# A change to a kernel

A Trainium2 kernel in raw Bass. Each change is traced through the code before it is run; then its result is given, and at the end why.

## The inputs

The reference program's inputs, by name, type and shape:

~~~text
L0_attn_a_x: float32 [8, 512, 128]
L0_attn_a_Wq: float32 [128, 128]
L0_attn_a_bq: float32 [128]
L0_attn_a_Wk: float32 [128, 128]
L0_attn_a_bk: float32 [128]
L0_attn_a_Wv: float32 [128, 128]
L0_attn_a_bv: float32 [128]
L0_attn_a_Wo: float32 [128, 128]
L0_attn_a_bo: float32 [128]
L0_attn_a_rel_emb: float32 [32, 16]
L0_attn_b_Wq: float32 [128, 128]
L0_attn_b_bq: float32 [128]
L0_attn_b_Wk: float32 [128, 128]
L0_attn_b_bk: float32 [128]
L0_attn_b_Wv: float32 [128, 128]
L0_attn_b_bv: float32 [128]
L0_attn_b_Wp: float32 [128, 128]
L0_attn_b_bp: float32 [128]
L0_ffn_gate_w: float32 [128, 8]
L0_ffn_gate_b: float32 [8]
L0_ffn_w1: float32 [8, 128, 512]
L0_ffn_b1: float32 [8, 512]
L0_ffn_w2: float32 [8, 512, 128]
L0_ffn_b2: float32 [8, 128]
L0_ffn_ws1: float32 [128, 512]
L0_ffn_bs1: float32 [512]
L0_ffn_ws2: float32 [512, 128]
L0_ffn_bs2: float32 [128]
~~~

## The kernel

This version passes the check below. Parts that the changes do not touch are left out, as marked.

~~~python
from contextlib import ExitStack
import concourse.bass as bass
from concourse import mybir
F32 = mybir.dt.float32
F32R = mybir.dt.float32r
BF16 = mybir.dt.bfloat16
F16 = mybir.dt.float16
ALU = mybir.AluOpType
ACT = mybir.ActivationFunctionType
AX = mybir.AxisListType
P = 128
NB, SEQ, D = 8, 512, 128
KB = SEQ // P
NBLK = NB * KB
H, HD = 16, 8
HH = H // 2
NGRP = H // 4
E, NE, HID = 8, 9, 512
HC = HID // P
# ... lines 20 to 23 left out
SCALE = float(HD) ** -0.5
PQ = [0, 0, 0, 1, 1, 2]
PK = [0, 1, 2, 0, 1, 0]
# ... lines 27 to 35 stand in the diff
ROWBANKS = [[(3, 0, 512)], [(2, 0, 384), (0, 384, 128)], [(1, 0, 256)]]
COLBANKS = [[(0, 0, 512)], [(1, 0, 384), (3, 384, 128)], [(2, 0, 256)]]
def settle(eng, passed):
# ... lines 39 to 51 stand in the diff
    block = ctx.enter_context(nc.Block())
    rows = x.rearrange("b (k p) d -> p (b k) d", p=P)
    @block.sync
    def _(sp):
# ... lines 56 to 58 left out
    def _(pool):
# ... lines 60 to 66 left out
class RelativeTables:
    COPIES = 16
    def __init__(self, nc, c, given, psum, room):
        self.nc = nc
        self.rel_emb, self.onehot, self.scratch = given
        self.keyhigh = c.sb("keyhigh", [P, H, NEAR], BF16)
        self.keylow = c.sb("keylow", [P, H, NEAR], F16)
        self.rowbias = c.sb("rowbias", [P, H, SEQ], BF16)
        self.rel, self.far = room[0][0:BUCKETS, 0:H], room[1][0:H, 2 * NV:2 * NV + 1]
        self.hot = room[0][0:BUCKETS, H:H + 2 * NV].rearrange("b (t n) -> b t n", t=2)
        self.vec = room[1][0:H, 0:2 * NV].rearrange("h (t n) -> h t n", t=2)
        self.parts = room[2][0:H, 0:3 * NV // 2].bitcast(BF16).rearrange("h (t n) -> h t n", t=3)
        self.up, self.down = psum
        names = "rel_loaded vec_full vec_chain vec_ready stored row_spread key_spread far_zeroed"
        self.s = {n: c.sem(n) for n in names.split()}
# ... lines 82 to 84 left out
    def store(self, sp):
        sp.wait_ge(self.s["vec_ready"], 1)
        dst = self.scratch.rearrange("t h c n -> h t c n")
        for t in range(3):
            sp.dma_start(dst[:, t], self.parts[:, t, :].unsqueeze(1).broadcast_to([H, self.COPIES, NV])).then_inc(
                self.s["stored"], 16)
        sp.wait_ge(self.s["stored"], 48)
# ... lines 92 to 97 left out
    def spread_rows(self, sp):
        self.spread(sp, 2, self.rowbias, 2 * P, 2 * P, "row_spread")
# ... lines 100 to 106 left out
        for t, bank in enumerate((self.up, self.down)):
            self.nc.tensor.matmul(bank[0:H, 0:NV], self.rel, self.hot[:, t, :], start=True,
                                  stop=True).then_inc(self.s["vec_full"], 1)
    def make_vectors(self, dve):
        nc, vec, parts, done = self.nc, self.vec, self.parts, [0]
        def link(ins):
            done[0] += 1
            ins.then_inc(self.s["vec_chain"], 1)
            dve.wait_ge(self.s["vec_chain"], done[0])
        dve.wait_ge(self.s["vec_full"], 2)
        link(nc.vector.tensor_copy(self.far, self.up[0:H, NV - 1:NV]))
        for t, bank in enumerate((self.up, self.down)):
# ... lines 119 to 121 left out
        link(nc.vector.memset(vec[:, 1, 2 * P:], MASK))
        nc.vector.tensor_copy(parts[:, 2, :], vec[:, 1, :])
        link(nc.vector.tensor_copy(parts[:, 0, :], vec[:, 0, :]))
# ... lines 125 to 130 stand in the diff
    def keys_ready(self, pe):
        pe.wait_ge(self.s["key_spread"], 32 * P // self.COPIES)
# ... lines 133 to 137 left out
class CausalTables:
    def __init__(self, nc, c):
        self.nc = nc
        self.keymask = c.sb("keymask", [P, P], BF16)
        self.rowmask = c.sb("rowmask", [P, SEQ], BF16)
# ... lines 143 to 149 stand in the diff
        nc.gpsimd.memset(self.rowmask[:], 0.0).then_inc(self.zeroed, 1)
        pool.wait_ge(self.zeroed, 2)
        nc.gpsimd.affine_select(out=self.keymask[:], in_=self.keymask[:], compare_op=ALU.is_ge, fill=MASK, base=0,
# ... lines 153 to 162 left out
def attention(nc, name, resid, ident, identb, half_power, passed, w, relative, scratch, maxima, zeros, loaded):
    with ExitStack() as ctx:
        c = Core(nc, ctx, name)
        scale = 1.0 if relative else SCALE
        qs = [c.sb(f"qs{i}", [P, H, SEQ], BF16) for i in range(2)]
        ks = [c.sb(f"ks{i}", [P, H, SEQ], BF16) for i in range(2)]
        wt = {n: c.sb(n, [P, D]) for n in ("wq", "wk", "wv", "wo")}
# ... lines 170 to 173 left out
        meanvar = c.sb("meanvar", [P, KB, 2])
        var_eps = c.sb("var_eps", [P, KB])
# ... lines 176 to 181 stand in the diff
        vaug = [c.sb(f"vaug{i}", [P, KB, H, 32]) for i in range(2)]
        rowmax = c.sb("rowmax", [P, H, KB])
        mrest = c.sb("mrest", [P, 2, KB, HH])
# ... lines 185 to 191 left out
        row_ps = [c.bank(f"row{i}") for i in range(3)]
        col_ps = [c.bank(f"col{i}") for i in range(3)]
        out_ps = c.bank("out")
# ... lines 195 to 202 stand in the diff
                 (5, "turn_ctx", 0, "cur"), (6, "turn_x", 0, "new2"), (7, "q", 0, "new2"), (8, "k", 0, "new2"),
                 (9, "turn_ctx", 1, "cur"), (10, "turn_max", 0, "new"), (11, "v", 0, "new"), (13, "turn_ctx", 2, "cur")]
        def valid(b, which):
            n = {"old": b - 1, "cur": b, "new": b + 1, "new2": b + 2}[which]
            return 0 <= n < NB
        EARLY = 6
        uses = {b: sorted((u[0] - EARLY * (b < 0 and u[3] == "new2"),) + u[1:] for u in SLOTS if valid(b, u[3]))
                for b in range(-2, NB + 1)}
        first_use, total = {}, 0
        for b in range(-2, NB + 1):
# ... lines 213 to 227 left out
        def earlier(like, base, what, arg):
            before = uses[like - 1]
            at = [n for n, u in enumerate(before) if u[1:3] == (what, arg)][0]
            return base - len(before) + at
        def number_of(like, base, what, arg):
            return base + [n for n, u in enumerate(uses[like]) if u[1:3] == (what, arg)][0]
# ... lines 234 to 236 left out
        def _(sp):
            tables.load(sp)
            for n in ("wq", "wk", "wv", "wo"):
                sp.dma_start(wt[n][:], w[n]).then_inc(s["w_loaded"], 16)
            sp.dma_start(bias_q[:], w["bq"].unsqueeze(1)).then_inc(s["w_loaded"], 16)
# ... lines 242 to 251 stand in the diff
                    for first, stride, count in runs:
                        of = scratch[par, which, first:first + (count if stride else 1), :, heads, :]
# ... lines 254 to 261 stand in the diff
                sp.wait_ge(s["m_stored"], stored)
                sp.dma_start(qs[par][MROW:MROW + 3, HH * half:HH * (half + 1), :],
                             maxima[half].rearrange("(a h) q -> a h q", a=3)).then_inc(s["m_loaded"], 16)
            def step(b, like, base):
# ... lines 266 to 273 stand in the diff
                        for which in range(2):
# ... lines 275 to 281 stand in the diff
                    if like == -2:
                        sp.dma_start(zeros, qs[0][0:3, 0:HH, :]).then_inc(s["zeros_stored"], 16)
# ... lines 284 to 296 stand in the diff
        def _(pool):
            def step(b, like, base):
                if 0 <= like + 2 < NB:
# ... lines 300 to 309 left out
                    for part in range(2):
                        pool.wait_ge(s["part_q"], m * 3 + part + 1)
                        src, dst = ((qk32, rest), (rest, qk32))[part]
# ... lines 313 to 321 left out
                    ins.then_inc(s["bias_added"], 1)
            run(pool, step)
        @block.tensor
        def _(pe):
# ... lines 326 to 332 stand in the diff
                    for blk, col, width in held:
                        ins = nc.tensor.matmul(row_ps[i][:, col:col + width], qs[par][:, h, P * blk:P * (blk + 1)],
                                               ks[par][:, h, 0:width], start=True, stop=True)
                    ins.then_inc(s["row_full"], 1)
# ... lines 337 to 363 left out
            def use(u, number, b, par):
                _, what, arg, which = u
                n = batch_of(b, which)
                npar = (par + {"old": 1, "cur": 0, "new": 1, "new2": 0}[which]) % 2
                if not (isinstance(number, int) and number == 0):
                    pe.wait_ge(s["work_read"], number)
                if what == "turn_x":
                    pe.wait_ge(s["xn_ready"], n + 1)
# ... lines 372 to 378 stand in the diff
                                               start=True, stop=True)
                elif what == "turn_max":
                    pe.wait_ge(s["m_split"], 2 * n + arg + 1)
# ... lines 382 to 393 left out
                elif what == "project":
                    for k in range(KB):
                        ins = nc.tensor.matmul(work[:, P * k:P * (k + 1)], ctxT[:, P * k:P * (k + 1)], wt["wo"][:],
                                               start=True, stop=True)
# ... lines 398 to 403 stand in the diff
                    if 0 <= like < NB:
# ... lines 405 to 409 left out
                    if h in (4, 8, 12) and 0 <= like < NB:
# ... lines 411 to 422 stand in the diff
                    if h % 4 == 0:
                        act.wait_ge(s["pv_done"], b * NGRP + h // 4 - 1)
                for i in range(3):
                    act.wait_ge(s["col_full"], b * (3 * H) + 3 * h + i + 1)
# ... lines 427 to 432 left out
            def read(u, number, b, par):
                _, what, arg, which = u
                n = batch_of(b, which)
                npar = (par + {"old": 1, "cur": 0, "new": 1, "new2": 0}[which]) % 2
                if what not in ("turn_x", "q", "k", "turn_max", "turn_out"):
# ... lines 438 to 443 stand in the diff
                elif what == "k":
                    ins = nc.scalar.activation(qk32[1][:], work[:], ACT.Identity, bias=bias_k[:])
                elif what == "turn_max":
                    if not (isinstance(n, int) and n == 0 and arg == 0):
                        act.wait_ge(s["m_stored"], n * 32 + 16 * arg)
                    ins = nc.scalar.copy(mT[:], work[0:3 * HH, :].bitcast(BF16)[:, 0:SEQ])
                else:
                    ins = nc.scalar.copy(ctxT[:], work[:])
                ins.then_inc(s["work_read"], 1)
            def round_part(b, like, base, h):
                for which, first in ((0, 7), (1, 8)):
                    part = h - first + EARLY * (like < 0)
                    if not 0 <= part < 3:
                        continue
                    m = b + 2
                    if part == 0:
                        act.wait_ge(s["work_read"], number_of(like, base, "qk"[which], 0) + 1)
# ... lines 461 to 481 left out
        def _(dve):
            def norm_stats(m):
                for k in range(KB):
                    ins = nc.vector.bn_stats(stats[:, k, :], resid[:, bass.ds(m * KB + k, 1), :].squeeze(1))
                ins.then_inc(s["ln_stats"], 1)
                dve.wait_ge(s["ln_stats"], m + 1)
                if not (isinstance(m, int) and m == 0):
                    dve.wait_ge(s["ln_rstd"], m)
                settle(dve, passed["dve"])
                for k in range(KB):
                    ins = nc.vector.bn_aggr(meanvar[:, k, :], stats[:, k, :])
                ins.then_inc(s["ln_mv"], 1)
# ... lines 494 to 515 left out
                nc.vector.tensor_scalar(mparts[:, :, 0, :], src, -1.0, None, ALU.mult).then_inc(s["m_chain"], 1)
# ... lines 517 to 520 left out
                nc.vector.tensor_copy(mparts[:, :, 1, :], mrest[:, 0]).then_inc(s["m_chain"], 1)
                dve.wait_ge(s["m_chain"], at + 3)
                nc.vector.tensor_tensor(mrest[:, 1], mrest[:, 0], mparts[:, :, 1, :], ALU.subtract).then_inc(s["m_chain"], 1)
                dve.wait_ge(s["m_chain"], at + 4)
                nc.vector.tensor_copy(mparts[:, :, 2, :], mrest[:, 1]).then_inc(s["m_split"], 1)
            def read(u, number, b, par):
                _, what, arg, which = u
                n = batch_of(b, which)
                npar = (par + {"old": 1, "cur": 0, "new": 1, "new2": 0}[which]) % 2
                if what == "turn_ctx":
                    dve.wait_ge(s["work_full"], number + 1)
                    turned = work[:].rearrange("p (x c) -> p x c", c=32)
                    count = n * NGRP + arg
                    nc.vector.reciprocal(rsum[:], turned[:, :, HD]).then_inc(s["r_ready"], 1)
                    dve.wait_ge(s["r_ready"], count + 1)
                    inv = rsum[:].rearrange("p (k t) -> p k t", t=4)
                    ins = nc.vector.tensor_tensor(ctxn[:, :, 4 * arg:4 * arg + 4, :],
# ... lines 538 to 543 stand in the diff
                    ins = nc.vector.tensor_tensor(vaug[npar][:, :, :, 0:HD],
                                                  work[:].rearrange("p (k h d) -> p k h d", h=H, d=HD), bias, ALU.add)
                    ins.then_inc(s["work_read"], 1)
# ... lines 547 to 552 left out
            def rest_of_k(m, part):
                if 0 <= part < 2:
                    dve.wait_ge(s["part_k"], m * 3 + part + 1)
                    src, dst = ((qk32, rest), (rest, qk32))[part]
                    nc.vector.tensor_tensor(dst[1][:], src[1][:], qkp[1][:, part], ALU.subtract).then_inc(s["rest_k"], 1)
            def prepare():
                tables.make_vectors(dve)
                for v in vaug:
                    nc.vector.memset(v[:, :, :, HD:32], 0.0).then_inc(s["v_set"], 1)
# ... lines 562 to 569 stand in the diff
                    if loaded:
# ... lines 571 to 584 stand in the diff
                    if h == 4 and 0 <= like and like + 2 < NB:
                        norm(b + 2)
                    for u, number in work_uses(like, base, h):
                        read(u, number, b, par)
                    if 0 <= like + 2 < NB:
                        rest_of_k(b + 2, h - 8 + EARLY * (like < 0))
                if like == -2:
                    prepare()
            run(dve, step)
def ffn(nc, name, resid, ident, identb, half_power, passed, w, out=None):
    with ExitStack() as ctx:
        c = Core(nc, ctx, name)
        xh, xl = c.sb("xh", [P, NBLK * P], F32R), c.sb("xl", [P, NBLK * P], F32R)
        acc = c.sb("acc", [P, NBLK * P])
        combT = c.sb("combT", [P, NBLK * P], BF16)
        pick = c.sb("pick", [P, E, P], BF16)
# ... lines 601 to 607 left out
        xnT = [c.sb(f"xnT{i}", [P, SEQ]) for i in range(2)]
        logit = c.sb("logit", [P, NBLK, E])
        tri = c.sb("tri", [P, E, E])
        want = c.sb("want", [P, E + 1])
        beats = c.sb("beats", [P, NBLK, E, E])
        less = c.sb("less", [P, KB, E, E])
        margin = c.sb("margin", [P, NBLK, E])
        top2 = c.sb("top2", [P, 2, NBLK, E])
        prod = c.sb("prod", [P, 2, NBLK, E])
        top = c.sb("top", [P, 2, NBLK])
        gap, ratio, wsum = (c.sb(n, [P, NBLK]) for n in ("gap", "ratio", "wsum"))
        share = c.sb("share", [P, 2, NBLK])
        comb, crest, crest2 = (c.sb(n, [P, NBLK, E]) for n in ("comb", "crest", "crest2"))
        cparts = c.sb("cparts", [P, NBLK, 3, E], BF16)
# ... lines 622 to 626 left out
        hh, hl = ([c.sb(f"{n}{i}", [P, HC, SEQ], F32R) for i in range(2)] for n in ("hh", "hl"))
# ... lines 628 to 630 left out
        out_ps = [c.bank(f"out{i}") for i in range(2)]
        weight_ps, turn_ps = c.bank("weight"), c.bank("turn")
# ... lines 633 to 639 stand in the diff
        LAST = NE - 1
        LAG = 3
        def run(eng, turn):
# ... lines 643 to 649 left out
            for b in range(NB):
# ... lines 651 to 656 stand in the diff
        def _(sp):
            def load(e, like):
# ... lines 659 to 681 left out
        def _(pool):
# ... lines 683 to 691 left out
            def rank(b):
                count = 4 * b
                def link(ins):
                    nonlocal count
                    count += 1
                    ins.then_inc(s["rank_chain"], 1)
                    pool.wait_ge(s["rank_chain"], count)
                pool.wait_ge(s["compared"], b + 1)
                ge = beats[:, blocks(b)]
                link(nc.gpsimd.tensor_tensor(ge, ge, tri[:].unsqueeze(1).broadcast_to([P, KB, E, E]), ALU.mult))
                link(nc.gpsimd.tensor_tensor(less[:], ge, ge.rearrange("p k e f -> p k f e"), ALU.subtract))
                for n in (4, 2):
                    link(nc.gpsimd.tensor_tensor(less[:, :, :, 0:n], less[:, :, :, 0:n], less[:, :, :, n:2 * n], ALU.add))
                nc.gpsimd.tensor_tensor(margin[:, blocks(b), :], less[:, :, :, 0], less[:, :, :, 1], ALU.add).then_inc(s["ranked"], 1)
                pool.wait_ge(s["ranked"], b + 1)
            def rank_constants():
                nc.gpsimd.memset(tri[:], 1.0).then_inc(s["zeroed"], 1)
                for n in range(E + 1):
                    nc.gpsimd.memset(want[:, n:n + 1], float(n + 1 - E))
                pool.wait_ge(s["zeroed"], 1)
                nc.gpsimd.affine_select(out=tri[:], in_=tri[:], compare_op=ALU.is_gt, fill=0.0, base=0,
                                        pattern=[[1, E], [-1, E]], channel_multiplier=0).then_inc(s["made"], 1)
                pool.wait_ge(s["made"], 1)
            def broadcast_constants():
                nc.gpsimd.memset(pick[:].bitcast(F32), 0.0).then_inc(s["zeroed"], 1)
                nc.gpsimd.memset(combT[:].bitcast(F32), 0.0).then_inc(s["zeroed"], 1)
                pool.wait_ge(s["zeroed"], 3)
                for part in range(3):
                    pool.wait_ge(s["made"], part + 1)
                    nc.gpsimd.affine_select(out=pick[:], in_=pick[:], compare_op=ALU.not_equal, fill=1.0, base=-E * part,
                                            pattern=[[-1, E], [0, P]], channel_multiplier=1).then_inc(s["made"], 1)
# ... lines 723 to 729 left out
                nc.gpsimd.tensor_copy(w2h[par][:], w2[par][:]).then_inc(s["w_high"], 1)
# ... lines 731 to 733 left out
                nc.gpsimd.tensor_tensor(w1l[par][:], w1[par][:], w1h[par][:].bitcast(F32), ALU.subtract).then_inc(s["w_split"], 1)
                nc.gpsimd.tensor_tensor(w2l[par][:], w2[par][:], w2h[par][:].bitcast(F32), ALU.subtract).then_inc(s["w_split"], 1)
            def turn(e, like, b):
# ... lines 737 to 741 left out
                if b == 1 and like + 1 < NE:
# ... lines 743 to 762 stand in the diff
            def turn_x(b):
# ... lines 764 to 769 left out
            def gate(b):
# ... lines 771 to 773 left out
                for k in range(KB):
# ... lines 775 to 791 stand in the diff
                    pe.wait_ge(s["w_split"], 2 * e + 1)
                if like == 0:
                    pe.wait_ge(s["xl_ready"], b + 1)
                for k in range(HC):
# ... lines 796 to 800 left out
                    nc.tensor.matmul(hid_ps[k][:], w1l[par][:, cols], xh[:, tokens(b)], start=False,
                                     stop=True).then_inc(s["hid_full"], 1)
# ... lines 803 to 808 stand in the diff
                                     start=True, stop=True).then_inc(s["weight_full"], 1)
                if b == 0:
                    pe.wait_ge(s["w_split"], 2 * e + 2)
# ... lines 812 to 820 left out
            def turn_back(b):
# ... lines 822 to 824 left out
                for k in range(KB):
                    n = b * KB + k
                    ins = nc.tensor.transpose(turn_ps[:, P * k:P * (k + 1)], acc[:, P * n:P * (n + 1)], ident[:])
# ... lines 828 to 835 stand in the diff
                    output(e - 1, like - 1, NB - 1)
                if like == 0 and b + 2 < NB:
# ... lines 838 to 843 stand in the diff
            pe.wait_ge(s["gate_loaded"], 64)
# ... lines 845 to 851 left out
        def _(act):
# ... lines 853 to 867 left out
            def rounded(like, b, t, k):
                if k == 0 and not (like == 0 and b < 2):
                    act.wait_ge(s["out_full"], t - 1)
                act.wait_ge(s["gelu_done"], t * HC + k + 1)
                nc.scalar.copy(hh[b % 2][:, k, :], hid[k][:]).then_inc(s["h_high"], 1)
# ... lines 873 to 878 stand in the diff
                    nc.scalar.activation(hid[k][:], hid_ps[k][:], ACT.Gelu,
                                         bias=b1[:, bass.ds(e, 1), k:k + 1].squeeze(1)).then_inc(s["gelu_done"], 1)
# ... lines 881 to 885 left out
                elif like > 0:
# ... lines 887 to 901 stand in the diff
            bring(0)
# ... lines 903 to 907 left out
        def _(dve):
            def norm_stats(b):
                for k in range(KB):
                    ins = nc.vector.bn_stats(stats[:, b % 2, k, :], resid[:, KB * b + k, :])
                ins.then_inc(s["ln_stats"], 1)
                dve.wait_ge(s["ln_stats"], b + 1)
                for k in range(KB):
                    ins = nc.vector.bn_aggr(meanvar[:, b % 2, k, :], stats[:, b % 2, k, :])
                ins.then_inc(s["ln_mv"], 1)
# ... lines 917 to 925 left out
            def logits(b):
# ... lines 927 to 931 left out
                nc.vector.tensor_tensor(beats[:, blocks(b)], mine.unsqueeze(2).broadcast_to([P, KB, E, E]),
                                        mine.unsqueeze(3).broadcast_to([P, KB, E, E]), ALU.is_ge).then_inc(s["compared"], 1)
            chained = [0]
            def link(ins):
# ... lines 936 to 962 stand in the diff
                dve.wait_ge(s["out_full"], t + 1)
                if like == 0:
                    nc.vector.tensor_scalar(acc[:, tokens(b)], out_ps[b % 2][:], bias, None, ALU.add).then_inc(s["combined"], 1)
# ... lines 966 to 968 left out
                    dve.wait_ge(s["added"], t - NB - 1)
# ... lines 970 to 982 stand in the diff
                                            ALU.subtract).then_inc(s["h_split"], 1)
# ... lines 984 to 987 left out
                if like == 0:
                    if b + 1 < NB:
                        logits(b + 1)
                    if b + 4 < NB:
# ... lines 992 to 999 stand in the diff
            norm_stats(1)
# ... lines 1001 to 1004 left out
                nc.vector.tensor_tensor(left[0][:], whole[0][:], part[0][:].bitcast(F32), ALU.subtract).then_inc(s["w_split"], 1)
# ... lines 1006 to 1014 left out
def hybrid(nc, x, a, m, f, rel_emb, onehot, out):
    nc.disable_value_cache = True
    with ExitStack() as ctx:
        resid = ctx.enter_context(nc.sbuf_tensor("resid", [P, NBLK, D], F32))
        ident = ctx.enter_context(nc.sbuf_tensor("ident", [P, P], F32))
        identb = ctx.enter_context(nc.sbuf_tensor("identb", [P, P], BF16))
        half_power = ctx.enter_context(nc.sbuf_tensor("half_power", [P, KB], F32))
        zeros = nc.dram_tensor("zeros", (3, HH, SEQ), BF16, kind="Internal").ap()
        scratch = nc.dram_tensor("qk_parts", (2, 2, 3, HD, H, SEQ), BF16, kind="Internal").ap()
# ... lines 1024 to 1042 left out
def kernel(**inputs):
# ... lines 1044 to 1048 left out
    def given(name, a):
        a = np.ascontiguousarray(a)
        arrays[f"in_{name}"] = a
        return nc.dram_tensor(f"in_{name}", a.shape, mybir.dt.from_np(a.dtype), kind="ExternalInput").ap()
# ... lines 1053 to 1075 left out
~~~

## The check

Each version is built for the chip and then run in the instruction-level simulator with its race detector on. The run must end, and the outputs must be finite and agree with the reference within bounds. A version can fail by a data race, a semaphore race, a deadlock, NaN or inf, wrong values, a read of memory that it has not written, or a refusal by the build. The simulator fills memory that was never written with NaN and refuses most reads of bytes that still belong to an earlier tile. The race detector takes semaphore waits and drains, with what follows from them, as order. Queue order serves between TensorE's matmuls and transposes, except in the row-tile case below; on another engine it does not order a compute instruction's write after an earlier compute instruction's read, whatever the distance. It also counts as data races, when nothing orders them, two engines on one PSUM bank and 32-partition quadrant, reads included; two matmuls from different row tiles of one tiling mode into one bank and quadrant; and two Pool instructions in which different Q7 cores both read or both write the same 16 partitions, the cores being counted from each operand's start partition. A wait on an engine's compute instruction covers its earlier compute instructions. Most reads of SBUF or PSUM bytes last written under another tensor's name are refused, padding included.

## Change 1, to the kernel above

~~~diff
--- before.py
+++ after.py
@@ -27,9 +27,11 @@
 NTERM = len(PQ)
 QRUNS = [(0, 0, 3), (1, 0, 2), (2, 0, 1)]
 KRUNS = [(0, 1, 3), (0, 1, 2), (0, 0, 1)]
+HALF_DMAS = len(QRUNS + KRUNS) + 1
 MROW = 96
 FAR = 113
 NEAR = P + FAR - 1
+TWO_ONES = float.fromhex("0x1.007f00p+0")
 NPB = 8
 PW = SEQ + (SEQ - P) + P + (SEQ - 2 * P)
 PCOL = {0: (0, 0), 1: (SEQ, P), 3: (2 * SEQ - P, 3 * P), 2: (2 * SEQ, 2 * P)}
@@ -39,13 +41,17 @@
     eng.sem_inc(passed, 1)
 class Core:
     def __init__(self, nc, ctx, prefix):
-        self.nc, self.ctx, self.prefix = nc, ctx, prefix
+        self.nc, self.ctx, self.prefix, self.sems = nc, ctx, prefix, []
+        ctx.callback(self.clear)
+    def clear(self):
+        self.nc.clear_and_free_semaphores(self.sems)
     def sb(self, name, shape, dt=F32):
         return self.ctx.enter_context(self.nc.sbuf_tensor(f"{self.prefix}_{name}", shape, dt))
     def bank(self, name, dt=F32):
         return self.ctx.enter_context(self.nc.psum_tensor(f"{self.prefix}_{name}_ps", [P, 2048 // (4 if dt == F32 else 2)], dt))
     def sem(self, name):
-        return self.ctx.enter_context(self.nc.semaphore(f"{self.prefix}_{name}"))
+        self.sems.append(self.nc.alloc_semaphore(f"{self.prefix}_{name}"))
+        return self.sems[-1]
 def load_constants(nc, ctx, x, resid, ident, identb, half_power, loaded):
     c = Core(nc, ctx, "init")
     zeroed, made = c.sem("zeroed"), c.sem("made")
@@ -125,6 +131,8 @@
         low = parts[:, 1, :].bitcast(F16)
         link(nc.vector.tensor_tensor(low, vec[:, 0, :], parts[:, 0, :], ALU.subtract))
         nc.vector.memset(low[:, 0:P - 1], 0.0).then_inc(self.s["vec_ready"], 1)
+    def banks_free(self, pe):
+        pe.wait_ge(self.s["vec_chain"], 2)
     def rows_ready(self, dve):
         dve.wait_ge(self.s["row_spread"], 16 * P // self.COPIES)
         dve.wait_ge(self.s["far_zeroed"], 1)
@@ -143,7 +151,7 @@
         self.zeroed, self.made = c.sem("mask_zeroed"), c.sem("mask_made")
     def load(self, sp):
         pass
-    store = spread_rows = spread_keys = look_up = make_vectors = load
+    store = spread_rows = spread_keys = look_up = make_vectors = banks_free = load
     def zero_far(self, pool):
         nc = self.nc
         nc.gpsimd.memset(self.keymask[:], 0.0).then_inc(self.zeroed, 1)
@@ -176,6 +184,8 @@
         rstd = c.sb("rstd", [P, KB])
         xn = c.sb("xn", [P, KB, D])
         xnT = [c.sb(f"xnT{i}", [P, SEQ]) for i in range(2)]
+        xh, xl = c.sb("xh", [P, SEQ], F32R), c.sb("xl", [P, SEQ], F32R)
+        wh, wl = ({n: c.sb(n + m, [P, D], F32R) for n in ("wq", "wk")} for m in "hl")
         qk32 = [c.sb(f"qk32_{i}", [P, SEQ]) for i in range(2)]
         rest = [c.sb(f"rest{i}", [P, SEQ]) for i in range(2)]
         qkp = [c.sb(f"qkp{i}", [P, 3, SEQ], BF16) for i in range(2)]
@@ -195,8 +205,8 @@
         work = c.bank("work")
         tables = RelativeTables(nc, c, relative, row_ps[0:2], prob) if relative else CausalTables(nc, c)
         names = ("w_loaded zeros_stored q_set k_set v_set bq_scaled ln_stats ln_mv ln_eps ln_rstd xn_ready part_q part_k rest_q rest_k "
-                 "scr_written half0_loaded half1_loaded row_full row_read m_chain m_split m_stored m_loaded col_full exp_done "
-                 " pv_done out_read work_full work_read r_ready bias_added").split()
+                 "scr_written half0_loaded0 half1_loaded0 half0_loaded1 half1_loaded1 row_full row_read m_chain m_split m_stored m_loaded col_full exp_done "
+                 " pv_done out_read work_full work_read r_ready bias_added w_high w_split xh_ready xl_ready").split()
         s = {n: c.sem(n) for n in names}
         block = ctx.enter_context(nc.Block())
         SLOTS = [(1, "turn_ctx", 3, "old"), (2, "turn_max", 1, "cur"), (3, "turn_out", 0, "old"), (4, "project", 0, "old"),
@@ -242,10 +252,7 @@
             sp.dma_start(bias_k[:], w["bk"].unsqueeze(1)).then_inc(s["w_loaded"], 16)
             sp.dma_start(bias_v[:], w["bv"].partition_broadcast(P)).then_inc(s["w_loaded"], 16)
             sp.dma_start(bias_o[:], w["bo"].partition_broadcast(P)).then_inc(s["w_loaded"], 16)
-            tables.store(sp)
-            tables.spread_rows(sp)
             def load_half(m, par, half):
-                sp.dma_start(qs[par][MROW:MROW + 3, HH * half:HH * (half + 1), :], zeros).then_inc(s[f"half{half}_loaded"], 16)
                 heads = slice(HH * half, HH * (half + 1))
                 for which, (dst, runs) in enumerate(((qs[par], QRUNS), (ks[par], KRUNS))):
                     t = 0
@@ -254,8 +261,10 @@
                         if not stride:
                             of = of.broadcast_to([count, HD, HH, SEQ])
                         of = of.rearrange("t d h n -> t d (h n)")
-                        sp.dma_start(dst[HD * t:HD * (t + count), heads, :], of).then_inc(s[f"half{half}_loaded"], 16)
+                        sp.dma_start(dst[HD * t:HD * (t + count), heads, :], of).then_inc(s[f"half{half}_loaded{par}"], 16)
                         t += count
+            def clear_max(par, half):
+                sp.dma_start(qs[par][MROW:MROW + 3, HH * half:HH * (half + 1), :], zeros).then_inc(s[f"half{half}_loaded{par}"], 16)
             def load_max(number, par, half, stored):
                 sp.wait_ge(s["work_read"], number + 1)
                 sp.dma_start(maxima[half], mT[:]).then_inc(s["m_stored"], 16)
@@ -266,8 +275,8 @@
                 par = like % 2
                 if 0 <= like < NB:
                     load_max(number_of(like, base, "turn_max", 1), par, 1, b * 32 + 32)
-                if 0 <= like + 1 < NB:
-                    load_max(number_of(like, base, "turn_max", 0), 1 - par, 0, b * 32 + 48)
+                    if like + 1 < NB:
+                        load_max(number_of(like, base, "turn_max", 0), 1 - par, 0, b * 32 + 48)
                 if 0 <= like + 2 < NB:
                     m = b + 2
                     for part in range(3):
@@ -275,7 +284,6 @@
                             sp.wait_ge(s[f"part_{'qk'[which]}"], m * 3 + part + 1)
                             sp.dma_start(scratch[par, which, part].rearrange("d h n -> h d n"),
                                          qkp[which][:, part]).then_inc(s["scr_written"], 16)
-                    sp.wait_ge(s["scr_written"], (m + 1) * 96)
                     if like < 0:
                         sp.wait_ge(s["q_set"], like + 3)
                         sp.wait_ge(s["k_set"], like + 3)
@@ -284,13 +292,20 @@
                         sp.wait_ge(s["zeros_stored"], 16)
                     if like >= 0:
                         sp.wait_ge(s["col_full"], b * (3 * H) + 3 * HH)
+                    clear_max(par, 0)
+                    sp.wait_ge(s["scr_written"], (m + 1) * 96)
                     load_half(m, par, 0)
-                if 0 <= like + 2 < NB:
+                    if like == -2:
+                        tables.store(sp)
+                        tables.spread_rows(sp)
                     if like >= 0:
                         sp.wait_ge(s["col_full"], b * (3 * H) + 3 * H)
-                    load_half(b + 2, par, 1)
+                    clear_max(par, 1)
+                    load_half(m, par, 1)
                 if like == -2:
                     tables.spread_keys(sp)
+                if like == -1:
+                    load_max(number_of(like, base, "turn_max", 0), 1 - par, 0, 16)
             run(sp, step)
             sp.wait_ge(s["w_loaded"], 128)
         @block.gpsimd
@@ -326,7 +341,7 @@
             pe.wait_ge(s["w_loaded"], 128)
             def rows(n, par, h):
                 if h % HH == 0:
-                    pe.wait_ge(s[f"half{h // HH}_loaded"], (n + 1) * ((len(QRUNS + KRUNS) + 1) * 16))
+                    pe.wait_ge(s[f"half{h // HH}_loaded{par}"], (n - par) * (HALF_DMAS * 8) + HALF_DMAS * 16)
                 for i, held in enumerate(ROWBANKS):
                     if not (isinstance(n, int) and n == 0 and h == 0):
                         pe.wait_ge(s["row_read"], n * (3 * H) + 3 * (h - 1) + i + 1)
@@ -372,7 +387,12 @@
                     for k in range(KB):
                         ins = nc.tensor.transpose(work[:, P * k:P * (k + 1)], xn[:, k, :], ident[:])
                 elif what in "qk":
-                    ins = nc.tensor.matmul(work[:], wt["w" + what][:], xnT[npar][:], start=True, stop=True)
+                    if what == "q":
+                        if isinstance(n, int) and n == 0:
+                            pe.wait_ge(s["w_split"], 2)
+                        pe.wait_ge(s["xl_ready"], n + 1)
+                    for m, (left, right) in enumerate(((wh, xh), (wh, xl), (wl, xh))):
+                        ins = nc.tensor.matmul(work[:], left["w" + what][:], right[:], start=(m == 0), stop=(m == 2))
                 elif what == "v":
                     for k in range(KB):
                         ins = nc.tensor.matmul(work[:, P * k:P * (k + 1)], xnT[npar][:, P * k:P * (k + 1)], wt["wv"][:],
@@ -398,6 +418,8 @@
                 ins.then_inc(s["work_full"], 1)
             def step(b, like, base):
                 par = like % 2
+                if like == -1:
+                    tables.banks_free(pe)
                 if like == 0:
                     tables.keys_ready(pe)
                 for h in range(H):
@@ -411,12 +433,14 @@
                         values(b, par, h // 4 - 1)
                     for u, number in work_uses(like, base, h):
                         use(u, number, b, par)
-                    if like == -2 and h == 0:
+                    if like == -2 and h == 2:
                         tables.look_up(pe)
             run(pe, step)
         @block.scalar
         def _(act):
             act.wait_ge(s["w_loaded"], 128)
+            for n in ("wq", "wk"):
+                nc.scalar.copy(wh[n][:], wt[n][:]).then_inc(s["w_high"], 1)
             act.wait_ge(s["bq_scaled"], 1)
             def probabilities(b, h):
                 if h >= NPB or not (isinstance(b, int) and b == 0):
@@ -438,6 +462,7 @@
                     return
                 act.wait_ge(s["work_full"], number + 1)
                 if what == "turn_x":
+                    nc.scalar.copy(xh[:], work[:]).then_inc(s["xh_ready"], 1)
                     ins = nc.scalar.copy(xnT[npar][:], work[:])
                 elif what == "q":
                     ins = nc.scalar.activation(qk32[0][:], work[:], ACT.Identity, bias=bias_qs[:], scale=scale)
@@ -538,6 +563,9 @@
                                                   turned.rearrange("p (k t) c -> p k t c", t=4)[:, :, :, 0:HD],
                                                   inv.unsqueeze(3).broadcast_to([P, KB, 4, HD]), ALU.mult)
                     ins.then_inc(s["work_read"], 1)
+                elif what == "turn_x":
+                    dve.wait_ge(s["work_read"], number + 1)
+                    nc.vector.tensor_tensor(xl[:], xnT[npar][:], xh[:].bitcast(F32), ALU.subtract).then_inc(s["xl_ready"], 1)
                 elif what == "v":
                     dve.wait_ge(s["work_full"], number + 1)
                     bias = bias_v[:].rearrange("p (h d) -> p h d", d=HD).unsqueeze(1).broadcast_to([P, KB, H, HD])
@@ -562,8 +590,7 @@
                 dve.wait_ge(s["v_set"], 2)
                 for v in vaug:
                     nc.vector.memset(v[:, :, :, HD:HD + 1], 1.0).then_inc(s["v_set"], 1)
-                nc.vector.memset(ks[1][:], 1.0).then_inc(s["k_set"], 1)
-            nc.vector.memset(ks[0][:], 1.0).then_inc(s["k_set"], 1)
+                nc.vector.memset(ks[1][:].bitcast(F32), TWO_ONES).then_inc(s["k_set"], 1)
             def step(b, like, base):
                 par = like % 2
                 if like < 0:
@@ -571,14 +598,21 @@
                         dve.wait_ge(loaded[like + 2], 16)
                     norm_stats(b + 2)
                     norm(b + 2)
-                if 0 <= like < NB:
+                if like == -2:
+                    dve.wait_ge(s["w_high"], 2)
+                    for n in ("wq", "wk"):
+                        nc.vector.tensor_tensor(wl[n][:], wt[n][:], wh[n][:].bitcast(F32), ALU.subtract).then_inc(s["w_split"], 1)
+                    nc.vector.memset(ks[0][:].bitcast(F32), TWO_ONES).then_inc(s["k_set"], 1)
+                if like == NB - 1:
                     split_max(b, 1, earlier(like, base, "turn_max", 0))
                 for h in range(H):
                     if like == -1 and h == 0:
                         tables.rows_ready(dve)
                     if 0 <= like + 1 < NB:
                         maxima(b + 1, h)
-                    if h == 9 and 0 <= like + 1 < NB:
+                    if h == 0 and 0 <= like < NB - 1:
+                        split_max(b, 1, earlier(like, base, "turn_max", 0))
+                    if h == 8 and 0 <= like + 1 < NB:
                         split_max(b + 1, 0, number_of(like, base, "turn_max", 1) if like >= 0 else None)
                     if h == 2 and 0 <= like and like + 2 < NB:
                         norm_stats(b + 2)
@@ -633,7 +667,7 @@
         logit_ps = weight_ps[:, 0:KB * E]
         names = ("gate_loaded w0_loaded w1_loaded w_high w_split  zeroed made ln_stats ln_mv ln_eps "
                  "ln_rstd xn_ready turned xnT_ready xh_ready xl_ready logit_full logit_read rank_chain ranked top_chain "
-                 "compared gap_ready ratio_ready parts_ready comb_full comb_read hid_full gelu_done h_high h_split out_full weight_full "
+                 "compared gap_ready ratio_ready parts_ready comb_read hid_full gelu_done h_high h_split out_full weight_full "
                  "weight_read combined added resid_added").split() + (["out_stored"] if out is not None else [])
         s = {n: c.sem(n) for n in names}
         block = ctx.enter_context(nc.Block())
@@ -651,6 +685,9 @@
                 turn(LAST, LAST, b)
         def tokens(b):
             return slice(SEQ * b, SEQ * (b + 1))
+        RATIOS = [(0, NB - 1), (1, 0)]
+        def halves(j):
+            return slice(NBLK // 2 * j, NBLK // 2 * (j + 1))
         def blocks(b):
             return slice(KB * b, KB * (b + 1))
         @block.sync
@@ -743,20 +780,20 @@
                     high(e + 1, like + 1)
                     low(e + 1, like + 1)
                 if like == 0:
-                    if b == 2:
-                        broadcast_constants()
-                    for n in ((), (), (), (0,), (1, 2), (3, 4), (5, 6), (7,))[b]:
-                        rank(n)
+                    if 3 <= b < 7:
+                        rank(2 * b - 6)
+                        rank(2 * b - 5)
                 else:
                     pool.wait_ge(s["combined"], e * NB + b + 1)
                     nc.gpsimd.tensor_tensor(acc[:, tokens(b)], acc[:, tokens(b)], scaled[b % 2][:], ALU.add).then_inc(s["added"], 1)
+            rank_constants()
             rstds(0)
             rstds(1)
             low_part(0)
             rstds(2)
             low_part(1)
             rstds(3)
-            rank_constants()
+            broadcast_constants()
             run(pool, turn)
         @block.tensor
         def _(pe):
@@ -775,17 +812,14 @@
                     ins = nc.tensor.matmul(logit_ps[:, E * k:E * (k + 1)], xnT[b % 2][:, P * k:P * (k + 1)], gate_w[:],
                                            start=True, stop=True)
                 ins.then_inc(s["logit_full"], 1)
-            def turn_comb():
-                pe.wait_ge(s["parts_ready"], 1)
-                for t in range(NBLK // 8):
-                    bank = (turn_ps, weight_ps)[t % 2]
-                    if t >= 2:
-                        pe.wait_ge(s["comb_read"], t - 1)
-                    for k in range(8):
-                        ins = nc.tensor.transpose(bank[0:3 * E, P // 2 * k:P // 2 * (k + 1)].bitcast(BF16),
-                                                  cparts[:, 8 * t + k].rearrange("p a e -> p (a e)"), identb[:])
-                    ins.then_inc(s["comb_full"], 1)
-                pe.wait_ge(s["comb_read"], NBLK // 8)
+            def turn_comb(n):
+                pe.wait_ge(s["parts_ready"], n // 2 + 1)
+                if n > 0:
+                    pe.wait_ge(s["comb_read"], n)
+                for k in range(8):
+                    ins = nc.tensor.transpose(turn_ps[0:3 * E, P // 2 * k:P // 2 * (k + 1)].bitcast(BF16),
+                                              cparts[:, 8 * n + k].rearrange("p a e -> p (a e)"), identb[:])
+                ins.then_inc(s["turned"], 1)
             def hidden(e, like, b):
                 par, t = like % 2, e * NB + b
                 if b == 0:
@@ -803,6 +837,8 @@
             def output(e, like, b):
                 par, t = like % 2, e * NB + b
                 if like > 0:
+                    if like == 1 and b % 2 == 0:
+                        pe.wait_ge(s["comb_read"], b // 2 + 1)
                     if not (like == 1 and b == 0):
                         pe.wait_ge(s["weight_read"], t - NB)
                     nc.tensor.matmul(weight_ps[:], pick[:, bass.ds(e - 1, 1), :].squeeze(1), combT[:, tokens(b)],
@@ -828,8 +864,6 @@
                 ins.then_inc(s["turned"], 1)
             def turn(e, like, b):
                 hidden(e, like, b)
-                if like == 1 and b == 1:
-                    turn_comb()
                 if b > 0:
                     output(e, like, b - 1)
                 elif like > 0:
@@ -838,6 +872,8 @@
                     turn_x(b + 2)
                 if like == 0 and b + 1 < NB:
                     gate(b + 1)
+                if like == 1 and b < NBLK // 8:
+                    turn_comb(b)
                 if like == LAST and b >= LAG:
                     turn_back(b - LAG)
             turn_x(0)
@@ -873,6 +909,10 @@
             def turn(e, like, b):
                 t = e * NB + b
                 for k in range(HC):
+                    if (like, b) in RATIOS and k == 2:
+                        half = RATIOS.index((like, b))
+                        act.wait_ge(s["gap_ready"], half + 1)
+                        nc.scalar.activation(ratio[:, halves(half)], gap[:, halves(half)], ACT.Exp).then_inc(s["ratio_ready"], 1)
                     act.wait_ge(s["hid_full"], t * HC + k + 1)
                     if not (like == 0 and b == 0):
                         act.wait_ge(s["h_split"], t * HC - HC + k + 1)
@@ -887,15 +927,11 @@
                     broadcast(e - 1, like - 1, NB - 1)
                 if like == 0 and b + 2 < NB:
                     bring(b + 2)
-                if like == 0 and b == NB - 1:
-                    act.wait_ge(s["gap_ready"], 1)
-                    nc.scalar.activation(ratio[:], gap[:], ACT.Exp).then_inc(s["ratio_ready"], 1)
-                if like == 1 and b == 0:
+                if like == 1 and b < NBLK // 8:
                     act.wait_ge(s["zeroed"], 3)
-                    for n in range(NBLK // 8):
-                        act.wait_ge(s["comb_full"], n + 1)
-                        nc.scalar.copy(combT[0:3 * E, 8 * P * n:8 * P * (n + 1)],
-                                       (turn_ps, weight_ps)[n % 2][0:3 * E, :].bitcast(BF16)).then_inc(s["comb_read"], 1)
+                    act.wait_ge(s["turned"], NB + b + 1)
+                    nc.scalar.copy(combT[0:3 * E, 8 * P * b:8 * P * (b + 1)],
+                                   turn_ps[0:3 * E, :].bitcast(BF16)).then_inc(s["comb_read"], 1)
             act.wait_ge(s["w0_loaded"], 32)
             nc.scalar.copy(w1h[0][:], w1[0][:]).then_inc(s["w_high"], 1)
             nc.scalar.copy(w2h[0][:], w2[0][:]).then_inc(s["w_high"], 1)
@@ -936,27 +972,32 @@
                 chained[0] += 1
                 ins.then_inc(s["top_chain"], 1)
                 dve.wait_ge(s["top_chain"], chained[0])
-            def top_gap():
-                dve.wait_ge(s["ranked"], NB)
+            HB = NBLK // 2
+            def top_gap(half):
+                at = halves(half)
+                dve.wait_ge(s["ranked"], NB // 2 * (half + 1))
                 for r in range(2):
-                    ins = nc.vector.tensor_tensor(top2[:, r], margin[:], want[:, r:r + E].unsqueeze(1).broadcast_to([P, NBLK, E]),
+                    ins = nc.vector.tensor_tensor(top2[:, r, at], margin[:, at], want[:, r:r + E].unsqueeze(1).broadcast_to([P, HB, E]),
                                                   ALU.is_equal)
                 link(ins)
-                link(nc.vector.tensor_tensor(prod[:], top2[:], logit[:].unsqueeze(1).broadcast_to([P, 2, NBLK, E]), ALU.mult))
-                link(nc.vector.tensor_reduce(top[:], prod[:], AX.X, ALU.add))
-                nc.vector.tensor_tensor(gap[:], top[:, 1], top[:, 0], ALU.subtract).then_inc(s["gap_ready"], 1)
-            def shares():
-                dve.wait_ge(s["ratio_ready"], 1)
-                link(nc.vector.tensor_scalar(wsum[:], ratio[:], 1.0, None, ALU.add))
-                link(nc.vector.reciprocal(share[:, 0], wsum[:]))
-                link(nc.vector.tensor_tensor(share[:, 1], ratio[:], share[:, 0], ALU.mult))
-                link(nc.vector.tensor_tensor(prod[:], top2[:], share[:].unsqueeze(3).broadcast_to([P, 2, NBLK, E]), ALU.mult))
-                link(nc.vector.tensor_tensor(comb[:], prod[:, 0], prod[:, 1], ALU.add))
-                link(nc.vector.tensor_copy(cparts[:, :, 0, :], comb[:]))
-                link(nc.vector.tensor_tensor(crest[:], comb[:], cparts[:, :, 0, :], ALU.subtract))
-                link(nc.vector.tensor_copy(cparts[:, :, 1, :], crest[:]))
-                link(nc.vector.tensor_tensor(crest2[:], crest[:], cparts[:, :, 1, :], ALU.subtract))
-                nc.vector.tensor_copy(cparts[:, :, 2, :], crest2[:]).then_inc(s["parts_ready"], 1)
+                link(nc.vector.tensor_tensor(prod[:, :, at], top2[:, :, at],
+                                             logit[:, at].unsqueeze(1).broadcast_to([P, 2, HB, E]), ALU.mult))
+                link(nc.vector.tensor_reduce(top[:, :, at], prod[:, :, at], AX.X, ALU.add))
+                nc.vector.tensor_tensor(gap[:, at], top[:, 1, at], top[:, 0, at], ALU.subtract).then_inc(s["gap_ready"], 1)
+            def shares(half):
+                at = halves(half)
+                dve.wait_ge(s["ratio_ready"], half + 1)
+                link(nc.vector.tensor_scalar(wsum[:, at], ratio[:, at], 1.0, None, ALU.add))
+                link(nc.vector.reciprocal(share[:, 0, at], wsum[:, at]))
+                link(nc.vector.tensor_tensor(share[:, 1, at], ratio[:, at], share[:, 0, at], ALU.mult))
+                link(nc.vector.tensor_tensor(prod[:, :, at], top2[:, :, at],
+                                             share[:, :, at].unsqueeze(3).broadcast_to([P, 2, HB, E]), ALU.mult))
+                link(nc.vector.tensor_tensor(comb[:, at], prod[:, 0, at], prod[:, 1, at], ALU.add))
+                link(nc.vector.tensor_copy(cparts[:, at, 0, :], comb[:, at]))
+                link(nc.vector.tensor_tensor(crest[:, at], comb[:, at], cparts[:, at, 0, :], ALU.subtract))
+                link(nc.vector.tensor_copy(cparts[:, at, 1, :], crest[:, at]))
+                link(nc.vector.tensor_tensor(crest2[:, at], crest[:, at], cparts[:, at, 1, :], ALU.subtract))
+                nc.vector.tensor_copy(cparts[:, at, 2, :], crest2[:, at]).then_inc(s["parts_ready"], 1)
             def combine(e, like, b):
                 t = e * NB + b
                 bias = b2[:, bass.ds(e, 1)]
@@ -970,13 +1011,11 @@
                 nc.vector.scalar_tensor_tensor(scaled[b % 2][:], out_ps[b % 2][:], bias, weight[b % 2][:], ALU.add,
                                                ALU.mult).then_inc(s["combined"], 1)
             def add_back(b):
-                dve.wait_ge(s["turned"], NB + b + 1)
+                dve.wait_ge(s["turned"], NB + NBLK // 8 + b + 1)
                 rows = resid[:, blocks(b), :].rearrange("p k d -> p (k d)")
                 nc.vector.tensor_tensor(rows, turn_ps[:], rows, ALU.add).then_inc(s["resid_added"], 1)
             def turn(e, like, b):
                 t = e * NB + b
-                if like == 1 and b == 0:
-                    shares()
                 for k in range(HC):
                     dve.wait_ge(s["h_high"], t * HC + k + 1)
                     nc.vector.tensor_tensor(hl[b % 2][:, k, :], hid[k][:], hh[b % 2][:, k, :].bitcast(F32),
@@ -992,8 +1031,10 @@
                         norm_stats(b + 4)
                     if b + 3 < NB:
                         norm(b + 3)
-                if like == 0 and b == NB - 1:
-                    top_gap()
+                if like == 0 and b >= NB - 2:
+                    top_gap(b - NB + 2)
+                if (like, b) in RATIOS:
+                    shares(RATIOS.index((like, b)))
                 if like == LAST and b >= LAG:
                     add_back(b - LAG)
             norm_stats(0)
~~~

### Trace

1. Diff, in order.
   - Constants HALF_DMAS and TWO_ONES.
   - Core now allocates its semaphores and clears them in a callback.
   - `banks_free` waits for vec_chain 2.
   - New SBUF xh, xl, wh, wl.
   - half loaded semaphores split by parity; w_high, w_split, xh_ready, xl_ready added.
   - SP: table store and row spread moved, clear_max split out of load_half, load_max for batch 0 moved to the end of like -1.
   - PE: new count for the half wait, three fp32r matmuls for q and k, look_up at h 2.
   - ACT: weight and xh copies.
   - DVE: xl, wl, both ks memsets, split_max positions.
   - ffn: comb_full dropped, ranks rescheduled, gap/ratio/shares in halves, turn_comb one bank at a time on `turned`.

2. TWO_ONES: 0x1.007f00 has the 23-bit mantissa 0x003F80, so its word is 0x3F803F80, two bf16 ones. The [P,H,512] bf16 tile becomes [P,H,256] fp32, and the memset fills every byte. The first k_set increment is for ks[0] at like -2, before the h loop; the second is for ks[1] in `prepare`. SP waits `like + 3`, which is 1 then 2. The order matches.

3. Callback: it is registered in `__init__`, before the block is entered, so ExitStack runs it after the block has exited. Could a DMA increment be outstanding at the clear? The half semaphores are awaited by PE, m_stored and w_loaded by SP, and row_spread and key_spread by DVE and PE. What the helper emits is not printed, and nothing printed argues against it.

4. Half counts: QRUNS + KRUNS is 6 runs, plus clear_max makes 7 DMAs, 112 per batch. PE waits `(n - par) * 56 + 112`: n=0 gives 112, n=1 gives 112, n=2 gives 224, n=7 gives 6*56+112 = 448 = 4*112. Could a later batch fill the count? Batch n+2 is issued after `col_full` of batch n, so PE has already passed the wait for n.

5. clear_max: it writes qs[par] rows 96 to 98 before the scr_written wait. For like >= 0, col_full at 3*HH covers the old readers of half 0, and 3*H those of half 1. The earlier load_max into those rows is covered too, since PE awaits m_loaded before its column work. The later load_max of batch m follows rows, maxima and the split, hence the half wait that includes clear_max. At like -2 zeros_stored is awaited first.

6. load_max: at like -1 the old target is -1*32+48 = 16, and the moved call uses 16. Does loading batch 1 first block it? That loading waits for part_q/part_k, q_set 2 and k_set 2, none of which needs m_loaded. For like 0 to 6 the call stays, and like 7 is excluded as before.

7. Table store: SP now loads half 0 of batch 0, then waits vec_ready. DVE makes vectors at the end of like -2, after PE's look_up at h 2; rest_of_k precedes it and needs only ACT rounds. No cycle. The parts live in prob tiles. ACT's first exp needs m_loaded for batch 0, which SP issues after `stored` 48, so the tiles are free.

8. Row banks: look_up fills row_ps 0 and 1, and rows(0) at like -1 no longer follows the store. `banks_free` waits vec_chain 2. Link 1 is the far copy. The loop over both banks is in lines 119 to 121, left out. If one link follows the loop, 2 covers both reads; if each bank has a link, the second read is open. The printed lines do not decide it.

9. xh and xl: ACT copies work to xh, then to xnT, and raises work_read. DVE waits `number + 1`, then subtracts. PE's q waits xl_ready n+1, which covers xh. Can the next turn_x overwrite xh under k's matmuls? ACT waits work_full for that transpose, and PE completes its matmuls in program order; the Trainium skill's TensorE page says MATMULs start and complete in program order. The DVE read of xh is covered because PE awaited xl_ready earlier. The three matmuls use start, none, stop in one bank. wl waits w_high 2, behind ACT's w_loaded 128, and w_split 2 guards PE.

10. Deadlock at h 6: DVE waits for ACT's turn_x after maxima(b+1, 6), with norm done at h 4. PE needs work_read and row_read already given. At like -2 the order is h 0, 1, 2, with the norm before it. This closes.

11. split_max: (b,1) now follows maxima(b+1,0), which writes head 0, while the split reads heads 8 to 15. PE needs it at h 2, and maxima 0 needs only rows(b+1,0). The half-0 split at h 8 has heads 0 to 7 done. The sequence, and so the m_chain count, is unchanged.

12. SBUF growth: xh and xl add 4 KiB, wh and wl 2 KiB. The attention total is large, but lines 185 to 191 are unseen, so the sum cannot be formed.

13. ffn ranks: at b=3 to 6 ranks 0,1; 2,3; 4,5; 6,7. compared 8 comes from DVE turn 6, so rank(7) can run. broadcast_constants precedes every rank, so zeroed is 1 then 3, and made goes 1 to 4. pick's selects reach PE through ranked, gap, ratio, shares and parts_ready.

14. Halves: top_gap(0) at turn 6 waits ranked 4; top_gap(1) at turn 7 waits 8. ACT at (0,7), k=2 waits gap_ready 1; at (1,0), k=2 it waits 2, given at DVE's end of (0,7). shares(0) there needs ratio_ready 1, already due; shares(1) at the end of (1,0) needs 2. All slices are 16 blocks and disjoint; chained writes into prod follow the linked reduce.

15. turn_comb: n=0,1 wait parts_ready 1; n=2,3 wait 2, given at the end of DVE (1,0). `turned` is 8 from turn_x, 9 to 12 from comb, so ACT's NB+b+1 fits and add_back's NB+4+b+1 fits. The transposes fill 24 partitions by 8*64 fp32 words, one bank, and combT receives 1024 columns, tokens 2n and 2n+1.

16. Weighing: no certain fault appears. The riskiest accesses are rows(0) on banks 0 and 1, held by `pe.wait_ge(self.s["vec_chain"], 2)`, and the xh overwrite, closed by ACT's work_full wait. The SBUF total and the hidden links remain as residual risk. The forecast is a pass.

Verdict before the run: it passes the check (chance of passing: 80 in 100).

### Result

The version failed with a semaphore race.

~~~text
SemaphoreRace: SP (I-84) increments semaphore 104:a_rel_loaded from 0 to 16 but is not ordered after Pool (I-80), which cleared it: on hardware the increment may land before that and be discarded.
~~~

## Trying a fix

The message says that SP's I-84 raises semaphore 104, `a_rel_loaded`, by 16 without being ordered after Pool's I-80, which cleared 104. `ctx.callback(self.clear)` runs after the block has exited, and `clear_and_free_semaphores` clears the numbers and frees them at once. The `init` Core thus likely hands 104 to attention, whose `RelativeTables` allocates `rel_loaded`. SP enters the next block and issues its load while Pool may still be clearing. Step 3 asked only about increments before the clear, not about those after it. The new callback set this off. A repair must make every engine wait for Pool after the clear. The shared `clear` does this for all Cores; a wait at one load would leave other reused numbers open.

~~~diff
--- before.py
+++ after.py
@@ -46,4 +46,5 @@
     def clear(self):
         self.nc.clear_and_free_semaphores(self.sems)
+        self.nc.all_engine_barrier()
     def sb(self, name, shape, dt=F32):
         return self.ctx.enter_context(self.nc.sbuf_tensor(f"{self.prefix}_{name}", shape, dt))
~~~

The barrier follows Pool's clear in its queue and precedes the next block on SP, so I-84 and every later use of a freed number come after the clear. The same line serves both later Cores. It adds no SBUF and changes no count of the kernel. The risks are the barrier call, which no printed line uses, and faults that the early stop hid: the links in lines 119 to 121, the SBUF total, and the new waits. Chance of passing: 77 in 100.

The patched version passed the check.

The pass confirms that the order missing after the clear was the fault, though the patched version was not run on a chip. The patch cures it and gives up any overlap of the next phase with the clear; a barrier after a clear that no reused number follows would order nothing needed. The try's "must make every engine wait" is wider than the rule: only the uses of a reused number have to come after its clear. That `init` hands 104 on was a guess at left-out lines, as was "both later Cores": `hybrid` takes `a`, `m` and `f`, and its calls are not printed.

## Why change 1 failed

The deciding rule comes from the message: an increment that is not ordered after a clear of its semaphore may be discarded. Before the change every Core took its semaphores through `ctx.enter_context(self.nc.semaphore(...))`, with no such callback.

A chip would be harmed too. The Trainium skill's architecture page says the engines run in parallel and synchronize only through semaphores. A late clear would erase the 16, and a wait for the load would likely never be met (not run).

The trace in hindsight. Step 3 went wrong. It asked "Could a DMA increment be outstanding at the clear?" and closed with "nothing printed argues against it". It never asked who reuses the freed numbers, and what orders the next Core's first increment after the clear.

The printed code raised that question. The new `clear` is one call with no barrier, it runs after the block's exit, and the next user may be another engine's queue, as in `tables.load(sp)` at the start of attention's SP program. Closing on the absence of a counterargument assumed an order that no printed line gives. The helper's body was not needed to ask for it.

Step 16 then left the callback out of the weighing and put the remaining risk on the row banks, xh, the SBUF total and hidden links. The patched version passed with all of these unchanged. The recounts in steps 2, 4, 6 and 13 agree with the printed lines.

To carry over. When a change clears and frees semaphores between phases, check both sides of the clear: that old increments and waits are done before it, and that a barrier or wait orders every engine's first use of a reused number after it.
